# A change to a kernel

A Trainium2 kernel in Tile for eight cores. Each change is traced through the code before it is run; then its result is given, and at the end why.

## The kernel

This version passes the check below.

~~~python
from concourse import mybir
import concourse.bass as bass
from concourse.masks import make_identity
ACT = mybir.ActivationFunctionType
ALU = mybir.AluOpType
AX = mybir.AxisListType
BF = mybir.dt.bfloat16
F32 = mybir.dt.float32
HF = mybir.dt.float16
T = 128
NP = 2
NS = 12
def input_shard_spec():
    return {
        "x": (("core_a", "core_b"), "hbm", None),
        "ctx_512": (("core_a", "core_b"), None, None),
    }
def kernel(tc, ins, outs):
    nc = tc.nc
    mm = nc.tensor.matmul
    from contextlib import ExitStack
    with ExitStack() as es:
        wp = es.enter_context(tc.sbuf_pool(name="wp", bufs=1))
        cp = es.enter_context(tc.sbuf_pool(name="cp", bufs=1))
        kp = es.enter_context(tc.sbuf_pool(name="kp", bufs=2))
        ps = es.enter_context(tc.psum_pool(name="ps", bufs=1))
        es2 = ExitStack()
        ps2 = es2.enter_context(tc.psum_pool(name="ps2", bufs=1))
        x = ins["x"].rearrange("b s f -> (b s) f")
        ctx = ins["ctx_512"].rearrange("b s f -> (b s) f")
        ctxs = cp.tile([128, 4, 128], BF, name="ctxs")
        nc.sync.dma_start(out=ctxs[:], in_=ctx.rearrange("(k p) f -> p k f", p=128))
        xin = cp.tile([128, NP, 512], BF, name="xin", tag="xin")
        nc.scalar.dma_start(out=xin[:], in_=x.rearrange("(t p) f -> p t f", p=128))
        gat = cp.tile([128, 4], BF, name="gat")
        nc.scalar.dma_start(out=gat[:, 0:2], in_=ins["g_xattn"][:].partition_broadcast(128))
        nc.scalar.dma_start(out=gat[:, 2:4], in_=ins["g_ffn"][:].partition_broadcast(128))
        wr0 = cp.tile([128, 4, 8], BF, name="wr0")
        nc.scalar.dma_start(out=wr0[:], in_=ins["L0_ffn_w_gate"].rearrange("(p k) e -> p k e", k=4))
        wr1 = cp.tile([128, 4, 32], BF, name="wr1")
        nc.scalar.dma_start(out=wr1[:], in_=ins["L1_ffn_gate_w"].rearrange("(p k) e -> p k e", k=4))
        slots = []
        for e in range(8):
            w = wp.tile([128, 4608], BF, name=f"L0_{e}", tag=f"P{NS - 8 + e}")
            slots.append(w)
        gu0 = [w[:, 0:2048].rearrange("p (k f) -> p k f", k=4) for w in slots]
        wd0 = [w[:, 2048:3072].rearrange("p (j f) -> p j f", j=2) for w in slots]
        sgu = [[slots[2 * k + h][:, 3072:4096] for h in range(2)] for k in range(4)]
        sd0 = [w[:, 4096:4608] for w in slots]
        shg = ins["L0_ffn_w_sh_gate_up"].rearrange("(p k) f -> p k f", k=4)
        for e in range(8):
            nc.sync.dma_start(out=slots[e][:, 3072:4096], in_=shg[:, e // 2, 1024 * (e % 2):1024 * (e % 2) + 1024])
        for e in range(8):
            nc.sync.dma_start(out=sd0[e], in_=ins["L0_ffn_w_sh_down"][128 * e:128 * e + 128, :])
        for e in range(8):
            nc.sync.dma_start(out=gu0[e], in_=ins["L0_ffn_w_gate_up"][e].rearrange("(p k) f -> p k f", k=4))
            nc.sync.dma_start(out=wd0[e], in_=ins["L0_ffn_w_down"][e].rearrange("(j p) h -> p j h", p=128))
        sg1 = wp.tile([128, 4, 384], BF, name="sg1")
        su1 = wp.tile([128, 4, 384], BF, name="su1")
        sd1 = wp.tile([128, 3, 512], BF, name="sd1")
        nc.sync.dma_start(out=sg1[:], in_=ins["L1_ffn_sg"].rearrange("(p k) f -> p k f", k=4))
        nc.sync.dma_start(out=su1[:], in_=ins["L1_ffn_su"].rearrange("(p k) f -> p k f", k=4))
        nc.sync.dma_start(out=sd1[:], in_=ins["L1_ffn_sd"].rearrange("(j p) h -> p j h", p=128))
        wg1, wu1, wd1 = [], [], []
        for q in range(16):
            w = wp.tile([128, 4608], BF, name=f"L1_{q}", tag=f"P{q % NS}")
            g = w[:, 0:1536].rearrange("p (z k f) -> p z k f", z=2, k=4)
            u = w[:, 1536:3072].rearrange("p (z k f) -> p z k f", z=2, k=4)
            d = w[:, 3072:4608].rearrange("p (j h) -> p j h", j=3)
            wg1.append(g)
            wu1.append(u)
            wd1.append(d)
            for z in range(2):
                nc.sync.dma_start(out=g[:, z], in_=ins["L1_ffn_wg"][2 * q + z].rearrange("(p k) f -> p k f", k=4))
                nc.sync.dma_start(out=u[:, z], in_=ins["L1_ffn_wu"][2 * q + z].rearrange("(p k) f -> p k f", k=4))
                nc.sync.dma_start(out=d[64 * z:64 * z + 64], in_=ins["L1_ffn_wd"][2 * q + z].rearrange("(j p) h -> p j h", p=64))
        idb = cp.tile([128, 128], BF, name="idb")
        make_identity(nc, idb[:])
        idh = cp.tile([128, 128], HF, name="idh")
        nc.vector.tensor_copy(idh[:], idb[:])
        idf = cp.tile([128, 128], F32, name="idf")
        nc.vector.tensor_copy(idf[:], idb[:])
        wr0f = cp.tile([128, 4, 8], F32, name="wr0f")
        nc.vector.tensor_copy(wr0f[:], wr0[:])
        wr1f = cp.tile([128, 4, 32], F32, name="wr1f")
        nc.vector.tensor_copy(wr1f[:], wr1[:])
        mhalf = cp.tile([128, 1], F32, name="mhalf")
        nc.gpsimd.memset(mhalf[:], -0.5)
        msk = cp.tile([128, 8], F32, name="msk")
        nc.gpsimd.memset(msk[:], 1.0)
        nc.gpsimd.affine_select(msk[:], msk[:], pattern=[[-16, 8]], compare_op=ALU.is_ge, fill=0.0, base=0, channel_multiplier=1)
        nc.gpsimd.affine_select(msk[:], msk[:], pattern=[[16, 8]], compare_op=ALU.is_ge, fill=0.0, base=15, channel_multiplier=-1)
        tg = cp.tile([128, 4], F32, name="tg")
        nc.scalar.activation(tg[:], gat[:], ACT.Tanh)
        kn = ps2.tile([128, 4, 128], BF, name="kn", tag="g", bufs=3)
        for k in range(4):
            nc.tensor.transpose(kn[:, k, :], ctxs[:, k, :], idb[:])
        kT = kp.tile([128, 512], BF, name="kT", tag="a", bufs=3)
        nc.vector.tensor_copy(kT[:], kn[:].rearrange("p k f -> p (k f)"))
        KT = cp.tile([128, 8, 512], BF, name="KT")
        for v in range(8):
            nc.vector.tensor_scalar(KT[:, v, :], kT[:], msk[:, v:v + 1], None, op0=ALU.mult)
        V = cp.tile([128, 4, 8, 32], BF, name="V")
        nc.gpsimd.memset(V[:], 1.0)
        nc.vector.tensor_copy(V[:, :, :, 0:16], ctxs[:].rearrange("p k (v d) -> p k v d", v=8))
        flags = {}
        cbs0 = {}
        owner = [None]
        spawned = []
        def until(f):
            while f not in flags:
                yield 0, 0.3
        joint = []
        pvd = ps.tile([128, 512], F32, name="pvd", tag="pv", bufs=1)
        nc.vector.memset(pvd[:], 0.0)
        x32 = []
        stt = {}
        for t in range(NP):
            xt = cp.tile([128, 512], F32, name=f"x32_{t}")
            nc.vector.tensor_copy(xt[:], xin[:, t, :])
            x32.append(xt)
        def stats(t, lo=0, hi=4):
            if lo == 0:
                stt[t] = kp.tile([128, 4, 6], F32, name="st", tag=f"st{t}")
            for c in range(lo, hi):
                nc.vector.bn_stats(stt[t][:, c, :], x32[t][:, 128 * c:128 * c + 128])
        def layernorm(t, dt=HF):
            mv = kp.tile([128, 2], F32, name="mv")
            nc.vector.bn_aggr(mv[:], stt[t][:])
            ve = kp.tile([128, 1], F32, name="ve")
            nc.vector.tensor_scalar_add(ve[:], mv[:, 1:2], 1e-5)
            rs = kp.tile([128, 1], F32, name="rs")
            nc.gpsimd.tensor_tensor(rs[:], ve[:], mhalf[:], op=ALU.pow)
            yield 0, 1.3, 1
            xn = kp.tile([128, 512], HF, name="xn") if dt == HF else cp.tile([128, 512], F32, name="xnf", tag="xin")
            xo, xi = xn[:], x32[t][:]
            if dt == HF:
                xo = xn[:].rearrange("p (g v d) -> p v g d", g=4, v=8)
                xi = xi.rearrange("p (v g d) -> p v g d", g=4, v=8)
            nc.vector.tensor_scalar(xo, xi, mv[:, 0:1], rs[:], op0=ALU.subtract, op1=ALU.mult)
            yield 0, 0.8, 1
            return xn
        def transposed32(xn, dst):
            pt = ps2.tile([128, 4, 128], F32, name="ptf", tag="S", bufs=3)
            for c in range(4):
                nc.tensor.transpose(pt[:, c, :], xn[:, c::4], idf[:])
            xf = kp.tile([128, 4, 128], F32, name="xf", bufs=1)
            nc.vector.tensor_copy(xf[:], pt[:])
            nc.scalar.copy(dst, pt[:])
            return xf
        def transposed(xn, strided):
            pt = ps2.tile([128, 4, 128], HF, name="pt", tag="S", bufs=3)
            for c in range(4):
                src = xn[:, c::4] if strided else xn[:, 128 * c:128 * c + 128]
                nc.tensor.transpose(pt[:, c, :], src, idh[:])
            xT = kp.tile([128, 4, 128], HF, name="xT")
            nc.vector.tensor_copy(xT[:], pt[:])
            return xT
        def attention(L, t, go=None, done=None):
            xn = yield from layernorm(t)
            qT = transposed(xn, False)
            yield 0.3, 0.5
            while go is not None and go not in flags:
                yield 0, 0.3
            pend = []
            def pv_step(p):
                v, kt, e, pv = p
                for g in range(4):
                    mm(pv[:, 4 * (v % 2) + g, 0:17], e[:, g, :], V[:, kt, v, 0:17],
                       start=(v % 2 == 0 and kt == 0 and g == 0),
                       stop=(v % 2 == 1 and kt == 3 and g == 3), skip_group_check=True)
                if kt == 3 and v % 2 == 1:
                    c = v // 2
                    rec = kp.tile([128, 8], F32, name="rec")
                    nc.vector.reciprocal(rec[:], pv[:, :, 16])
                    tmp = kp.tile([128, 8, 16], F32, name="tmp")
                    nc.vector.scalar_tensor_tensor(tmp[:], pv[:, :, 0:16], tg[:, L:L + 1],
                                                   rec[:].unsqueeze(2).broadcast_to([128, 8, 16]), op0=ALU.mult, op1=ALU.mult)
                    xs = x32[t][:, 128 * c:128 * c + 128]
                    nc.vector.tensor_tensor(xs, xs, tmp[:].rearrange("p h d -> p (h d)"), op=ALU.add)
                    stats(t, c, c + 1)
            for v in range(8):
                pv = pvd[:, 256 * (v // 2 % 2):256 * (v // 2 % 2) + 256].rearrange("p (h d) -> p h d", h=8)
                for kt in range(4):
                    S = ps2.tile([128, 4, T], F32, name="S", tag="S", bufs=3)
                    mm(S[:].rearrange("p g t -> p (g t)"), KT[:, v, kt * 128:kt * 128 + 128],
                       qT[:].rearrange("p g t -> p (g t)"), start=True, stop=True)
                    e = kp.tile([128, 4, T], BF, name="e", tag="e", bufs=5)
                    nc.scalar.activation(e[:], S[:], ACT.Exp, scale=0.25)
                    if owner[0] is None:
                        owner[0] = (L, t)
                    if len(pend) >= 2 and owner[0] == (L, t):
                        pv_step(pend.pop(0))
                    pend.append((v, kt, e, pv))
                    yield 0.37, 0.3 * (kt % 2), 1
            if done:
                flags[done] = 1
            yield 0, 0.6, 1
            while owner[0] not in (None, (L, t)):
                yield 0, 0.2, 1
            for p in pend:
                pv_step(p)
            owner[0] = None
            yield 0.3, 1.6, 1
        def router0(t, xT):
            lg = ps2.tile([128, 8], F32, name="lg", tag="S", bufs=3)
            for k in range(4):
                mm(lg[:], xT[:, k, :], wr0f[:, k, :], start=(k == 0), stop=(k == 3))
            l = kp.tile([128, 8], F32, name="l")
            nc.scalar.copy(l[:], lg[:])
            yield 0.4, 1.0, 1
            m8 = kp.tile([128, 8], F32, name="m8")
            nc.vector.max(m8[:], l[:])
            nm = kp.tile([128, 1], F32, name="nm")
            nc.vector.tensor_scalar_mul(nm[:], m8[:, 0:1], -1.0)
            ex = kp.tile([128, 8], F32, name="ex")
            nc.scalar.activation(ex[:], l[:], ACT.Exp, bias=nm[:])
            yield 0, 1.5, 1
            em = kp.tile([128, 8], F32, name="em")
            sm = kp.tile([128, 1], F32, name="sm")
            nc.vector.scalar_tensor_tensor(em[:], l[:], m8[:, 1:2], ex[:], op0=ALU.is_ge, op1=ALU.mult, accum_out=sm[:])
            rr = kp.tile([128, 1], F32, name="rr")
            nc.vector.reciprocal(rr[:], sm[:])
            cb = kp.tile([128, 8], F32, name="cb")
            nc.vector.tensor_scalar_mul(cb[:], em[:], rr[:])
            for h in range(2):
                cx = kp.tile([128, 4, 128], HF, name="cx", tag="cx", bufs=1)
                nc.vector.tensor_copy(cx[:], cb[:, 4 * h:4 * h + 4].unsqueeze(2).broadcast_to([128, 4, 128]))
                yield 0, 1.3, 1
                pc = ps2.tile([128, 4, T], F32, name="pc", tag="S", bufs=3)
                for e in range(4):
                    mm(pc[:, e, :], cx[:, e, :], idh[:], start=True, stop=True)
                nc.scalar.copy(cbs0[t][:, 4 * h:4 * h + 4, :], pc[:])
                yield 0.27, 0.4, 1
            flags[f"cb{t}"] = 1
        def router1(t, xT):
            lg = ps2.tile([128, 32], F32, name="lg", tag="S", bufs=3)
            for k in range(4):
                mm(lg[:], xT[:, k, :], wr1f[:, k, :], start=(k == 0), stop=(k == 3))
            l = kp.tile([128, 32], F32, name="l1")
            nc.scalar.copy(l[:], lg[:])
            th = kp.tile([128, 32], F32, name="th1")
            nc.scalar.activation(th[:], lg[:], ACT.Tanh, scale=0.5)
            yield 0.4, 1.0, 1
            m8 = kp.tile([128, 8], F32, name="m8")
            nc.vector.max(m8[:], l[:])
            nc.vector.tensor_scalar(th[:], th[:], 0.5, 0.5, op0=ALU.mult, op1=ALU.add)
            em = kp.tile([128, 32], F32, name="em1")
            sm = kp.tile([128, 1], F32, name="sm")
            nc.vector.scalar_tensor_tensor(em[:], l[:], m8[:, 5:6], th[:], op0=ALU.is_ge, op1=ALU.mult, accum_out=sm[:])
            nc.vector.tensor_scalar_add(sm[:], sm[:], 1e-20)
            rr = kp.tile([128, 1], F32, name="rr")
            nc.vector.reciprocal(rr[:], sm[:])
            cb = kp.tile([128, 32], F32, name="cb1")
            nc.vector.tensor_scalar_mul(cb[:], em[:], rr[:])
            for h in range(4):
                cx = kp.tile([128, 8, 64], HF, name="cx1", tag="cx1", bufs=2)
                nc.vector.tensor_copy(cx[:], cb[:, 8 * h:8 * h + 8].unsqueeze(2).broadcast_to([128, 8, 64]))
                yield 0, 1.3, 1
                pc = ps2.tile([128, 4, T], F32, name="pc", tag="S", bufs=3)
                for e in range(4):
                    mm(pc[:, e, :], cx[:, 2 * e:2 * e + 2, :].rearrange("p a b -> p (a b)"), idh[:], start=True, stop=True)
                nc.scalar.copy(cbs1[:, 4 * h:4 * h + 4, t, :], pc[:])
                yield 0.27, 0.4, 1
            flags[f"cr{t}"] = 1
        def silu_mul(gu, cbs):
            n, w = gu.shape[1], gu.shape[3]
            th = kp.tile([128, n, w], F32, name="th", tag="th")
            nc.scalar.activation(th[:], gu[:, :, 0, :], ACT.Tanh, scale=0.5)
            nc.vector.scalar_tensor_tensor(th[:], th[:], 1.0, gu[:, :, 0, :], op0=ALU.add, op1=ALU.mult)
            a = kp.tile([128, n, w], HF, name="a", tag="a", bufs=3)
            nc.vector.scalar_tensor_tensor(a[:], th[:], 0.5, gu[:, :, 1, :], op0=ALU.mult, op1=ALU.mult)
            if cbs is not None:
                nc.vector.tensor_tensor(a[:], a[:], cbs, op=ALU.mult)
            return a
        def pipeline(units):
            gus, acts = {}, {}
            N = len(units)
            for n in range(N + 2):
                first = True
                if n < N:
                    gen = units[n][0]()
                    while True:
                        try:
                            y = next(gen)
                        except StopIteration as ex:
                            gus[n] = ex.value
                            break
                        if first and 1 <= n and y[0] > 0:
                            acts[n - 1] = silu_mul(gus.pop(n - 1), units[n - 1][1])
                            first = False
                        yield y
                elif n == N:
                    acts[n - 1] = silu_mul(gus.pop(n - 1), units[n - 1][1])
                if n >= 2:
                    yield from units[n - 2][2](acts.pop(n - 2))
        def ffn0(t, go=None):
            xn = yield from layernorm(t, F32)
            xT = kp.tile([128, 4, 128], HF, name="xT")
            xf = transposed32(xn, xT[:])
            yield 1.1, 0.7, 1
            cbs0[t] = cbs = kp.tile([128, 8, T], HF, name="cbs", bufs=2)
            spawned.append(router0(t, xf))
            if go:
                yield from until(go)
            def shared(grp):
                def gu_fn():
                    gu = ps2.tile([128, 2, 2, T], F32, name="gu", tag="g", bufs=3)
                    for m in range(2):
                        for z in range(2):
                            for k in range(4):
                                lw = sgu[k][z][:, (2 * grp + m) * 128:(2 * grp + m) * 128 + 128]
                                mm(gu[:, m, z, :], lw, xT[:, k, :], start=(k == 0), stop=(k == 3))
                        yield 0.53, 0
                    return gu
                def down(a):
                    for m in range(2):
                        mm(acc[:], a[:, m, :], sd0[2 * grp + m], start=(grp == 0 and m == 0), stop=False)
                    yield 0.53, 0
                return gu_fn, None, down
            def routed(e):
                def gu_fn():
                    yield from until(f"cb{t}")
                    gu = ps2.tile([128, 2, 2, T], F32, name="gu", tag="g", bufs=3)
                    for m in range(2):
                        for z in range(2):
                            for k in range(4):
                                lw = gu0[e][:, k, 256 * z + m * 128:256 * z + m * 128 + 128]
                                mm(gu[:, m, z, :], lw, xT[:, k, :], start=(k == 0), stop=(k == 3))
                        yield 0.53, 0
                    return gu
                def down(a):
                    for m in range(2):
                        mm(acc[:], a[:, m, :], wd0[e][:, m, :], start=False, stop=(e == 7 and m == 1))
                    yield 0.53, 0
                return gu_fn, cbs[:, e, :].unsqueeze(1).broadcast_to([128, 2, T]), down
            acc = ps.tile([128, 512], F32, name="acc", tag="acc", bufs=1)
            yield from pipeline([shared(g) for g in range(4)] + [routed(e) for e in range(8)])
            nc.vector.scalar_tensor_tensor(x32[t][:], acc[:], tg[:, 2:3], x32[t][:], op0=ALU.mult, op1=ALU.add)
            stats(t)
            yield 0, 2.4, 1
        xT2 = kp.tile([128, 4, 2, T], HF, name="xT2", bufs=1)
        cbs1 = cp.tile([128, 16, 2, T], HF, name="cbs1")
        accs = {}
        accn = {0: 0, 1: 0}
        def f1_group(q, js, ts):
            w = len(ts) * T
            xs = [xT2[:, k, ts[0]:ts[-1] + 1] for k in range(4)]
            def gu_fn():
                if q is not None:
                    for t in ts:
                        yield from until(f"cr{t}")
                if joint:
                    gu = joint[0].tile([128, 3, 2, 256], F32, name="gu", tag="G", bufs=2)
                else:
                    gu = ps2.tile([128, 2, 2, T], F32, name="gu", tag="g", bufs=3)
                gu = gu[:, 0:len(js), :, 0:w]
                for n, j in enumerate(js):
                    for z in range(2):
                        for k in range(4):
                            if q is None:
                                mm(gu[:, n, z, :], (sg1, su1)[z][:, k, 128 * j:128 * j + 128], xs[k], start=(k == 0), stop=(k == 3))
                            else:
                                for hf in range(2):
                                    mm(gu[64 * hf:64 * hf + 64, n, z, :], (wg1, wu1)[z][q][:, hf, k, 64 * j:64 * j + 64], xs[k],
                                       start=(k == 0), stop=(k == 3))
                    yield 0.53 * len(ts), 0
                return gu
            def down(a):
                for n, j in enumerate(js):
                    wd = sd1[:, j, :] if q is None else wd1[q][:, j, :]
                    for m, t in enumerate(ts):
                        if t not in accs:
                            accs[t] = ps.tile([128, 512], F32, name=f"acc{t}", tag="acc" if t == 0 else "pv", bufs=1)
                        accn[t] += 1
                        mm(accs[t][:], a[:, n, m * T:m * T + T], wd, start=(accn[t] == 1), stop=(accn[t] == 51))
                    if accn[ts[0]] == 51 and ts == [0]:
                        fin(0)
                yield 0.27 * len(ts) * len(js), 0
            cb = None
            if q is not None:
                cb = cbs1[:, q, ts[0]:ts[-1] + 1].rearrange("p t f -> p (t f)").unsqueeze(1).broadcast_to([128, len(js), w])
            return gu_fn, cb, down
        def ffn1_pre(t):
            xn = yield from layernorm(t, F32)
            xf = transposed32(xn, xT2[:, :, t, :])
            yield 1.1, 0.7, 1
            spawned.append(router1(t, xf))
        def fin(t):
            nc.vector.scalar_tensor_tensor(res[t][:], accs[t][:], tg[:, 3:4], x32[t][:], op0=ALU.mult, op1=ALU.add)
        def chain0():
            yield from attention(0, 0, None, "a00")
            yield from ffn0(0)
            flags["f00"] = 1
            yield from attention(1, 0, "a01", "a10")
            yield from ffn1_pre(0)
            yield from until("f01")
            yield from pipeline([f1_group(q, js, [0]) for q in [None] + list(range(QA)) for js in ([0, 1], [2])])
            flags["g0"] = 1
        def chain1():
            yield from attention(0, 1, "a00", "a01")
            yield from ffn0(1, "f00")
            flags["f01"] = 1
            yield from attention(1, 1, "a10")
            yield from ffn1_pre(1)
            yield from until("cr1")
            yield from until("g0")
            es2.close()
            joint.append(es.enter_context(tc.psum_pool(name="ps3", bufs=1)))
            yield from pipeline([f1_group(q, [0, 1, 2], [1]) for q in [None] + list(range(QA))]
                                + [f1_group(q, [0, 1, 2], [0, 1]) for q in range(QA, NS)]
                                + [f1_group(q, [0, 1, 2], [0]) for q in range(NS, 16)]
                                + [f1_group(q, [0, 1, 2], [1]) for q in range(NS, 16)])
        def sched(gens):
            now = 0.0
            st = [[0.0, 0, g] for g in gens]
            while st or spawned:
                while spawned:
                    st.append([now, 1, spawned.pop()])
                ok = [c for c in st if c[0] <= now + 0.1]
                if not ok:
                    now = min(c[0] for c in st)
                    continue
                c = max(ok, key=lambda c: (c[1], -c[0]))
                y = next(c[2], None)
                if y is None:
                    st.remove(c)
                    continue
                now += y[0]
                c[0] = now + y[1]
                c[1] = y[2] if len(y) > 2 else 0
        QA = 6
        res = [cp.tile([128, 512], BF, name=f"res{t}") for t in range(NP)]
        with tc.manual_schedule(engines={mybir.EngineType.PE, mybir.EngineType.Activation, mybir.EngineType.DVE}):
            for t in range(NP):
                stats(t)
            sched([chain0(), chain1()])
            fin(1)
        ev = [cp.tile([128, 8, 512], BF, name=f"every{t}") for t in range(NP)]
        o = outs[0].rearrange("b s f -> (b s) f").rearrange("(r t p) f -> t p r f", r=8, t=NP)
        with tc.collective(replica_groups=[list(range(8))], shared_outs=[ev[0][:], ev[1][:]], sems=NP) as cc:
            for t in range(NP):
                cc.remote_dma_broadcast_einops(ev[t][:], res[t][:], remote_sem=cc.sems[t], repeat="R p f -> S p R f")
            for t in range(NP):
                cc.wait_inc(cc.sems[t], 16, acquire=[ev[t][:]])
        for t in range(NP):
            for h in range(4):
                eng = nc.sync if h % 2 == 0 else nc.scalar
                eng.dma_start(out=o[t, :, 2 * h:2 * h + 2], in_=ev[t][:, 2 * h:2 * h + 2])
~~~

## The check

Each version is built for the chip and then run in the instruction-level simulator with its race detector on. The run must end, and the outputs must be finite and agree with the reference within bounds. A version can fail by a data race, a semaphore race, a deadlock, NaN or inf, wrong values, a read of memory that it has not written, or a refusal by the build. The simulator fills memory that was never written with NaN and refuses most reads of bytes that still belong to an earlier tile. Tile gives a tile its slot at its first write; tiles of one tag take their slots in the order in which the code first writes them, while other ready work may be reordered; a deadlock over slots is found when the kernel is built.

## Change 1, to the kernel above

~~~diff
--- before.py
+++ after.py
@@ -103,6 +103,23 @@
         V = cp.tile([128, 4, 8, 32], BF, name="V")
         nc.gpsimd.memset(V[:], 1.0)
         nc.vector.tensor_copy(V[:, :, :, 0:16], ctxs[:].rearrange("p k (v d) -> p k v d", v=8))
+        sq = kp.tile([128, 512], F32, name="sq", tag="xf", bufs=1)
+        cf = ctxs[:].rearrange("p k f -> p (k f)")
+        nc.vector.tensor_tensor(sq[:], cf, cf, op=ALU.mult)
+        nk = kp.tile([128, 32], F32, name="nk")
+        nc.vector.reduce_sum(nk[:], sq[:].rearrange("p (v d) -> p v d", d=16), axis=AX.X)
+        nm1 = kp.tile([128, 1], F32, name="nm1")
+        nc.vector.reduce_max(nm1[:], nk[:], axis=AX.X)
+        big = kp.tile([128, 1], BF, name="big")
+        nc.vector.tensor_scalar(big[:], nm1[:], 200.0, None, op0=ALU.is_gt)
+        ones = kp.tile([128, 1], BF, name="ones")
+        nc.vector.memset(ones[:], 1.0)
+        nbig = ps2.tile([1, 1], F32, name="nbig", tag="S", bufs=3)
+        mm(nbig[:], big[:], ones[:], start=True, stop=True)
+        nbi = cp.tile([1, 1], mybir.dt.int32, name="nbi")
+        nc.vector.tensor_copy(nbi[:], nbig[:])
+        ET = mybir.EngineType
+        unsafe = nc.values_load(nbi[0:1, 0:1], engines=(ET.PE, ET.Activation, ET.DVE), min_val=0, max_val=128)
         flags = {}
         cbs0 = {}
         owner = [None]
@@ -116,14 +133,15 @@
         x32 = []
         stt = {}
         for t in range(NP):
-            xt = cp.tile([128, 512], F32, name=f"x32_{t}")
+            xt = kp.tile([128, 512], F32, name=f"x32_{t}", tag=f"x32_{t}")
             nc.vector.tensor_copy(xt[:], xin[:, t, :])
             x32.append(xt)
-        def stats(t, lo=0, hi=4):
+        def stats(t, lo=0, hi=4, x=None):
+            x = x32[t] if x is None else x
             if lo == 0:
                 stt[t] = kp.tile([128, 4, 6], F32, name="st", tag=f"st{t}")
             for c in range(lo, hi):
-                nc.vector.bn_stats(stt[t][:, c, :], x32[t][:, 128 * c:128 * c + 128])
+                nc.vector.bn_stats(stt[t][:, c, :], x[:, 128 * c:128 * c + 128])
         def layernorm(t, dt=HF):
             mv = kp.tile([128, 2], F32, name="mv")
             nc.vector.bn_aggr(mv[:], stt[t][:])
@@ -144,7 +162,7 @@
             pt = ps2.tile([128, 4, 128], F32, name="ptf", tag="S", bufs=3)
             for c in range(4):
                 nc.tensor.transpose(pt[:, c, :], xn[:, c::4], idf[:])
-            xf = kp.tile([128, 4, 128], F32, name="xf", bufs=1)
+            xf = kp.tile([128, 4, 128], F32, name="xf", tag="xf", bufs=1)
             nc.vector.tensor_copy(xf[:], pt[:])
             nc.scalar.copy(dst, pt[:])
             return xf
@@ -156,6 +174,31 @@
             xT = kp.tile([128, 4, 128], HF, name="xT")
             nc.vector.tensor_copy(xT[:], pt[:])
             return xT
+        def safe_attention(L, t, qT, xnew):
+            S = ps2.tile([128, 512], F32, name="S", tag="S", bufs=3)
+            pt = ps2.tile([128, 4, 128], BF, name="S", tag="S", bufs=3)
+            o = ps2.tile([128, 32], F32, name="S", tag="S", bufs=3)
+            e = kp.tile([128, 4, 128], BF, name="es", bufs=1)
+            eT = kp.tile([128, 4, 128], BF, name="est", bufs=1)
+            mx = kp.tile([128, 1], F32, name="mx", bufs=1)
+            rec = kp.tile([128, 1], F32, name="recs", bufs=1)
+            for v in range(8):
+                for g in range(4):
+                    h = 16 * (4 * v + g)
+                    mm(S[:], qT[:, g, :], KT[:, v, :], start=True, stop=True)
+                    nc.vector.reduce_max(mx[:], S[:], axis=AX.X)
+                    nc.vector.tensor_scalar_mul(mx[:], mx[:], -0.25)
+                    nc.scalar.activation(e[:].rearrange("p k f -> p (k f)"), S[:], ACT.Exp, scale=0.25, bias=mx[:])
+                    for k in range(4):
+                        nc.tensor.transpose(pt[:, k, :], e[:, k, :], idb[:])
+                    nc.vector.tensor_copy(eT[:], pt[:])
+                    for k in range(4):
+                        mm(o[:, 0:17], eT[:, k, :], V[:, k, v, 0:17], start=(k == 0), stop=(k == 3))
+                    nc.vector.reciprocal(rec[:], o[:, 16:17])
+                    nc.vector.tensor_tensor(rec[:], rec[:], tg[:, L:L + 1], op=ALU.mult)
+                    nc.vector.scalar_tensor_tensor(xnew[:, h:h + 16], o[:, 0:16], rec[:], x32[t][:, h:h + 16], op0=ALU.mult, op1=ALU.add)
+            for c in range(4):
+                nc.vector.bn_stats(stt[t][:, c, :], xnew[:, 128 * c:128 * c + 128])
         def attention(L, t, go=None, done=None):
             xn = yield from layernorm(t)
             qT = transposed(xn, False)
@@ -163,6 +206,7 @@
             while go is not None and go not in flags:
                 yield 0, 0.3
             pend = []
+            xnew = kp.tile([128, 512], F32, name=f"x32_{t}", tag=f"x32_{t}")
             def pv_step(p):
                 v, kt, e, pv = p
                 for g in range(4):
@@ -176,9 +220,9 @@
                     tmp = kp.tile([128, 8, 16], F32, name="tmp")
                     nc.vector.scalar_tensor_tensor(tmp[:], pv[:, :, 0:16], tg[:, L:L + 1],
                                                    rec[:].unsqueeze(2).broadcast_to([128, 8, 16]), op0=ALU.mult, op1=ALU.mult)
-                    xs = x32[t][:, 128 * c:128 * c + 128]
-                    nc.vector.tensor_tensor(xs, xs, tmp[:].rearrange("p h d -> p (h d)"), op=ALU.add)
-                    stats(t, c, c + 1)
+                    xs = slice(128 * c, 128 * c + 128)
+                    nc.vector.tensor_tensor(xnew[:, xs], x32[t][:, xs], tmp[:].rearrange("p h d -> p (h d)"), op=ALU.add)
+                    stats(t, c, c + 1, xnew)
             for v in range(8):
                 pv = pvd[:, 256 * (v // 2 % 2):256 * (v // 2 % 2) + 256].rearrange("p (h d) -> p h d", h=8)
                 for kt in range(4):
@@ -201,6 +245,9 @@
             for p in pend:
                 pv_step(p)
             owner[0] = None
+            with tc.If(unsafe != 0):
+                safe_attention(L, t, qT, xnew)
+            x32[t] = xnew
             yield 0.3, 1.6, 1
         def router0(t, xT):
             lg = ps2.tile([128, 8], F32, name="lg", tag="S", bufs=3)
~~~

### Trace

1. The hunks in order.
 - Before `flags`: `sq` (tag `xf`), `nk`, `nm1`, `big`, `ones`, PSUM `nbig` (tag `S`), int32 `nbi`, and a register `unsafe` on PE, ACT and DVE.
 - `x32_{t}` moves from `cp` to `kp`, so two slots per tag; `stats` gets an argument `x`.
 - `xf` gets the explicit tag `xf`, bufs=1.
 - `safe_attention`: three PSUM tiles of tag `S`, SBUF `es`, `est`, `mx`, `recs`.
 - `attention` writes `xnew` instead of updating `x32[t]` in place.
 - After the last `pv_step` comes `tc.If(unsafe != 0)`, then `x32[t] = xnew`.

2. The flag operands. `cf` is [128, 512] bf16, written by the first sync DMA. `sq` is fp32, all SBUF on VectorE. `sq` viewed as (v d) with d=16 gives 32 groups, the width of `nk`. `nm1` and `big` are [128, 1]; the comparison writes 1.0 or 0.0, exact in bf16, and no sum is made in bf16. `mm(nbig[:], big[:], ones[:])` has K=128, M=1, N=1 and fills the [1, 1] tile. The count is at most 128, so the int32 copy is exact and in `max_val=128`. Every operand is written before its first read.

3. Which way does the branch go? `nk` is the squared length of a 16-wide key. For unit normal inputs its mean is 16 and 200 is far out in the tail, so `unsafe` should be 0. The drawing function is not printed, so the scale is not certain; both paths therefore need tracing. With the flag clear, the query is layer-normalised over 512 features, length at most about 22.6, and a key is at most about 14.1 long. The exponent is at most 0.25 × 22.6 × 14.1 ≈ 80, whose exp is finite in fp32 and bf16. The fast path can stay finite.

4. Slots of `x32_0`. Trip one: the initial tile takes slot A and is written from `xin`. In `attention(0, 0)`, `xnew` first gets a write in `pv_step` at v=1, kt=3, c=0, and takes slot B. Middle: v=3 and v=5 fill columns 128 to 383. Last: v=7 fills 384 to 511. All 512 columns are written before `x32[t] = xnew`. The old tile's last reader is the final line of `safe_attention`. `ffn0` then updates slot B in place. In `attention(1, 0)` a third tile needs slot A; its readers all precede, in code order, the new first write. No cycle arises, and the old residual is still there for the branch.

5. Does some reader keep the wrong tile? `stats(t, c, c + 1, xnew)` reads the slice just written; at c=0 it makes a fresh `st`, and `lo` 1, 2 and 3 reuse it. After the branch `layernorm`, the update in `ffn0` and `fin` index `x32[t]`, which now names `xnew`. The assignment stands before the yield, so no other generator sees an intermediate state of its own `t`.

6. Lifetime of `qT` has grown: `safe_attention` reads it after the pending `pv_step`s. Its tag `xT` has two slots. Chain 0 holds one and chain 1 the other. Chain 0's next `xT` is written in `ffn0(0)`, after the branch of `attention(0, 0)`; chain 1 is the same. Each chain holds one at a time, since `ffn0` finishes its last `gu_fn` before `attention(1, t)` transposes again. Two slots suffice.

7. Could the branch starve on tag `S`? `S`, `pt` and `o` occupy all three slots at once. At that point the other chain may have `S`, `ptf`, `lg` or `pc` tiles, or the `pt` of `transposed`. Each of these is read in the same stretch that writes it, with no yield between: `Exp` follows the score matmul, `nc.scalar.copy` follows `pc`, and the copies of `lg` precede its yield. So every earlier `S` tile has its readers ahead of the branch on the fixed engine orders, and the three tiles can be granted. Their users end within the branch. `e` tiles held in the other chain's `pend` use tag `e`, not `es`.

8. The branch body. `S` is [128, 512] fp32, one bank. `qT[:, g, :]` against `KT[:, v, :]` yields queries on partitions, and the pairing fp16 with bf16 already stands in the passing score matmul with the roles swapped; neither is fp32. `pt` is bf16, as `e` and `idb` are, and an aligned even run of 128, so the 2-byte transpose rule in the Trainium skill's "PSUM — Partial Sum Buffer" is met. `o[:, 0:17]` accumulates over k=0..3 in its own bank; column 16 is the sum of ones. `h = 16 * (4 * v + g)` agrees with the (v g d) view in `layernorm`: first 0, middle v=4, g=0 at 256, last 496. The `scalar_tensor_tensor` has one PSUM tensor input, `o`, and one SBUF tensor input. The bias is the fp32 [128, 1] `mx`, equal to -0.25 times the row maximum, matching `scale=0.25`. The values agree with the fast path.

9. In-place `mx` and `rec`, and one-slot tiles rewritten 32 times: do these race? They are tracked tiles outside any critical section, so the waits are generated. The engine-to-PSUM turns (PE write, VectorE reduce, ScalarE exp) share a bank but depend on one another through the tile.

10. The branch itself. Its body uses PE, ACT and DVE alone, exactly the engines given to `values_load`. Pending work elsewhere is weight DMA on SP: `L1_4` takes tag `P4` after `L0_0` is released, well after the first branch. If a branch had to drain SP, that would be a cycle; nothing printed puts SP in it. How the builder treats a branch inside `manual_schedule` is not shown.

11. Space. Twelve `P` tags take 110592 bytes and the shared L1 weights 9216, so `wp` is 119808. `cp` without `x32` is about 42080, mostly `ev` 16384, `KT` 8192 and `cbs1` 8192. `kp` comes to about 45200: `x32` 8192, `th` 6144, `e` 5120, `a` 4608, `cbs` 4096, `xn`, `xf`, `xT`, `xT2`, `cx1` 2048 each, `es` and `est` 2048 together, the rest small. The total is near 207100 against about 212992 usable by the Trainium skill's "SBUF — State Buffer". It fits with some 5.9 KB over. `sq` adds nothing, as it shares `xf`. PSUM stays at 2 + 3 + 3 = 8 banks.

12. `sq` and `xf` share one slot. `sq` is last read by the reduction into `nk`, ahead of the first `transposed32`. Later `xf` use keeps its earlier single-slot order.

13. Weighing. No shape, slot, lifetime or operand fault was found. The riskiest new access is the conditional rewrite of `xnew` from `x32[t]`; the two-slot tag together with `x32[t] = xnew` after the branch closes it. The residual doubt is the builder's handling of branches among fixed orders with SP loads pending, a build-time deadlock if anything. The forecast is a pass.

Verdict before the run: it passes the check (chance of passing: 72 in 100).

### Result

The version passed the check.

## Why change 1 passed

A near version deadlocked:

~~~text
concourse.bass_interp.DeadlockException: Deadlock detected!
Tile e_693 (needed by I-687, BassTileConditionalBlock from kernel.py::248) is waiting for a slot of tag 'e' (without tag= or offset=, a tile's tag is its name) of pool 'kp' (bufs=5); only 2 of that tag's slots are held (by e_667, e_671), but this control-flow block can't start until as many are free as its body uses.
Tile L1_4_194 (needed by I-195, InstDMACopy from kernel.py::74) is waiting for a slot of tag 'P4' of pool 'wp' (bufs=1); all of that tag's slots are held by L0_0_120.
[cut]
~~~

From that version to this one:

~~~diff
--- before.py
+++ after.py
@@ -176,23 +176,23 @@
             return xT
         def safe_attention(L, t, qT, xnew):
+            S = ps2.tile([128, 512], F32, name="S", tag="S", bufs=3)
+            pt = ps2.tile([128, 4, 128], BF, name="S", tag="S", bufs=3)
+            o = ps2.tile([128, 32], F32, name="S", tag="S", bufs=3)
+            e = kp.tile([128, 4, 128], BF, name="es", bufs=1)
+            eT = kp.tile([128, 4, 128], BF, name="est", bufs=1)
+            mx = kp.tile([128, 1], F32, name="mx", bufs=1)
+            rec = kp.tile([128, 1], F32, name="recs", bufs=1)
             for v in range(8):
                 for g in range(4):
                     h = 16 * (4 * v + g)
-                    S = ps2.tile([128, 512], F32, name="S", tag="S", bufs=3)
                     mm(S[:], qT[:, g, :], KT[:, v, :], start=True, stop=True)
-                    mx = kp.tile([128, 1], F32, name="mx")
                     nc.vector.reduce_max(mx[:], S[:], axis=AX.X)
                     nc.vector.tensor_scalar_mul(mx[:], mx[:], -0.25)
-                    e = kp.tile([128, 4, 128], BF, name="e", tag="e", bufs=5)
                     nc.scalar.activation(e[:].rearrange("p k f -> p (k f)"), S[:], ACT.Exp, scale=0.25, bias=mx[:])
-                    pt = ps2.tile([128, 4, 128], BF, name="S", tag="S", bufs=3)
                     for k in range(4):
                         nc.tensor.transpose(pt[:, k, :], e[:, k, :], idb[:])
-                    eT = kp.tile([128, 4, 128], BF, name="e", tag="e", bufs=5)
                     nc.vector.tensor_copy(eT[:], pt[:])
-                    o = ps2.tile([128, 32], F32, name="S", tag="S", bufs=3)
                     for k in range(4):
                         mm(o[:, 0:17], eT[:, k, :], V[:, k, v, 0:17], start=(k == 0), stop=(k == 3))
-                    rec = kp.tile([128, 1], F32, name="recs")
                     nc.vector.reciprocal(rec[:], o[:, 16:17])
                     nc.vector.tensor_tensor(rec[:], rec[:], tg[:, L:L + 1], op=ALU.mult)
~~~

The place most likely to break is slot supply at `tc.If(unsafe != 0)`. The deciding rule comes from the message: for a tag of which its body's tiles hold no slot yet, a control-flow block cannot start "until as many are free as its body uses".

In the near version the body made `e` and `eT` from tag `e` on every one of 32 trips. Two of the five slots were held by `e_667` and `e_671`, so three were free and the body's demand exceeded that; it was likely all five. The two held tiles are likely the other chain's `pend` entries. While `owner[0]` names someone else that chain calls no `pv_step`, so every `e` tile it makes stays in `pend`, and the `pv_step` readers are written after this branch. Block and tiles therefore waited on each other. The `L1_4_194` line is likely a consequence: `L0_0_120` is released only after `ffn0`, which stood behind the block.

Here `name="es", bufs=1` and `name="est", bufs=1` give the branch its own tags, with one tile each before the loops, so `pend` no longer matters. Tag `S` is still shared and the body uses all three slots. It stays safe because every other `S` tile is read before its generator yields, as with `Exp` directly after the score `mm`. The near version got no program, so nothing reached a chip. Whether the run entered the branch is not shown.

The trace in hindsight. The forecast was right. Step 7 decided it: it counted three `S` slots, showed that other `S` tiles are read before a yield, and noted that `pend` uses "tag `e`, not `es`".

Step 4 is false in "The old tile's last reader is the final line of `safe_attention`". The final line is `bn_stats` on `xnew`; the last reader of `x32[t]` is the `scalar_tensor_tensor` in the loops.

Step 11 recounts to 119808 + 42080 + 45184 = 207072 of about 212,800 bytes. The pass settles step 10's doubt for the build: the branch is accepted among the fixed orders with SP loads pending. Step 3's expectation that `unsafe` is 0 rested on unprinted inputs and remains open.

To carry over. When a conditional block is added between interleaved generators, compare the slots of each tag that its body uses with those still held by tiles whose readers come after the block; give the block its own tags where some are held.
